# Attention output phase: the last row units move from Vector to GpSimd, and the closing group statistics are rebuilt from direct deviations with squares on Scalar

A Trainium2 kernel in raw Bass, reviewed for correctness before it was run.

## The reference

~~~python
import numpy as np
import jax
import jax.numpy as jnp
def _softmax(x, axis=-1):
    return jax.nn.softmax(x, axis=axis)
def _gelu(x):
    return jax.nn.gelu(x, approximate=True)
def _silu(x):
    return jax.nn.silu(x)
def _sigmoid(x):
    return jax.nn.sigmoid(x)
def _layernorm(x, axis=-1, eps=1e-05):
    m = jnp.mean(x, axis=axis, keepdims=True)
    v = jnp.var(x, axis=axis, keepdims=True)
    return (x - m) / jnp.sqrt(v + eps)
def _scatter_add(tgt, idx, src, axis=0):
    return tgt.at[idx].add(src)
def _segment_sum(src, seg, n):
    return jax.ops.segment_sum(src, seg, n)
kernel_name = 'mk_conv_preact_d2_conv_nhwc192_r2_d35baf'
def setup_inputs(seed: int=0):
    np.random.seed(seed)
    _w = jnp.asarray
    def _rec_inputs():
        import jax
        import jax.numpy as jnp
        _gk = jax.random.key(seed)
        x = -0.0002221 + 1 * jax.random.normal(jax.random.fold_in(_gk, 1), (2, 128, 128, 96), jnp.float32)
        return x
    x = _rec_inputs()
    def _L0_conv_setup():
        import jax, jax.numpy as jnp
        import numpy as np
        DN = ('NHWC', 'HWIO', 'NHWC')
        def _mdta(x, w_qkv, b_qkv, w_dw, b_dw, temperature, w_out, b_out):
            B, H, W, C = x.shape
            heads = temperature.shape[1]
            c = C // heads
            qkv = jax.lax.conv_general_dilated(x, w_qkv, (1, 1), 'SAME', dimension_numbers=DN) + b_qkv
            qkv = jax.lax.conv_general_dilated(qkv, w_dw, (1, 1), 'SAME', dimension_numbers=DN, feature_group_count=3 * C) + b_dw
            q, k, v = jnp.split(qkv, 3, axis=-1)
            def to_heads(t):
                return t.reshape(B, H * W, heads, c).transpose(0, 2, 3, 1)
            q, k, v = (to_heads(q), to_heads(k), to_heads(v))
            q = q / jnp.maximum(jnp.linalg.norm(q, axis=-1, keepdims=True), 1e-12)
            k = k / jnp.maximum(jnp.linalg.norm(k, axis=-1, keepdims=True), 1e-12)
            attn = jnp.einsum('bhcn,bhdn->bhcd', q, k) * temperature
            attn = jax.nn.softmax(attn, axis=-1)
            out = jnp.einsum('bhcd,bhdn->bhcn', attn, v)
            out = out.transpose(0, 3, 1, 2).reshape(B, H, W, C)
            out = jax.lax.conv_general_dilated(out, w_out, (1, 1), 'SAME', dimension_numbers=DN) + b_out
            return out
        key = jax.random.key(seed)
        ks = jax.random.split(key, 5)
        B, H, W, C = (2, 128, 128, 96)
        heads = 4
        x = jax.random.normal(ks[0], (B, H, W, C), dtype=jnp.float32)
        w_qkv = jax.random.normal(ks[1], (1, 1, C, 3 * C), dtype=jnp.float32) * 0.05
        b_qkv = jnp.zeros((3 * C,), dtype=jnp.float32)
        w_dw = jax.random.normal(ks[2], (3, 3, 1, 3 * C), dtype=jnp.float32) * 0.05
        b_dw = jnp.zeros((3 * C,), dtype=jnp.float32)
        temperature = jnp.ones((1, heads, 1, 1), dtype=jnp.float32)
        w_out = jax.random.normal(ks[3], (1, 1, C, C), dtype=jnp.float32) * 0.05
        b_out = jnp.zeros((C,), dtype=jnp.float32)
        return {'x': x, 'w_qkv': w_qkv, 'b_qkv': b_qkv, 'w_dw': w_dw, 'b_dw': b_dw, 'temperature': temperature, 'w_out': w_out, 'b_out': b_out}
    _L0_conv_all = _L0_conv_setup()
    _L0_conv_in = {k: v for k, v in _L0_conv_all.items() if k in ('w_qkv', 'b_qkv', 'w_dw', 'b_dw', 'temperature', 'w_out', 'b_out')}
    del _L0_conv_all
    def _L1_conv_setup():
        import jax, jax.numpy as jnp
        import numpy as np
        G = 16
        K = 3
        key = jax.random.key(seed)
        feature = jax.random.normal(key, (2, 64, 96, 96), dtype=jnp.float32)
        return {'feature': feature}
    _L1_conv_all = _L1_conv_setup()
    _L1_conv_in = {k: v for k, v in _L1_conv_all.items() if k in ()}
    del _L1_conv_all
    return {'x': x, 'L0_conv_w_qkv': _L0_conv_in['w_qkv'], 'L0_conv_b_qkv': _L0_conv_in['b_qkv'], 'L0_conv_w_dw': _L0_conv_in['w_dw'], 'L0_conv_b_dw': _L0_conv_in['b_dw'], 'L0_conv_temperature': _L0_conv_in['temperature'], 'L0_conv_w_out': _L0_conv_in['w_out'], 'L0_conv_b_out': _L0_conv_in['b_out']}
def reference(x, L0_conv_w_qkv, L0_conv_b_qkv, L0_conv_w_dw, L0_conv_b_dw, L0_conv_temperature, L0_conv_w_out, L0_conv_b_out):
    import jax
    import jax.numpy as jnp
    def _L0_conv_ref(x, w_qkv, b_qkv, w_dw, b_dw, temperature, w_out, b_out):
        import jax, jax.numpy as jnp
        import numpy as np
        DN = ('NHWC', 'HWIO', 'NHWC')
        def _mdta(x, w_qkv, b_qkv, w_dw, b_dw, temperature, w_out, b_out):
            B, H, W, C = x.shape
            heads = temperature.shape[1]
            c = C // heads
            qkv = jax.lax.conv_general_dilated(x, w_qkv, (1, 1), 'SAME', dimension_numbers=DN) + b_qkv
            qkv = jax.lax.conv_general_dilated(qkv, w_dw, (1, 1), 'SAME', dimension_numbers=DN, feature_group_count=3 * C) + b_dw
            q, k, v = jnp.split(qkv, 3, axis=-1)
            def to_heads(t):
                return t.reshape(B, H * W, heads, c).transpose(0, 2, 3, 1)
            q, k, v = (to_heads(q), to_heads(k), to_heads(v))
            q = q / jnp.maximum(jnp.linalg.norm(q, axis=-1, keepdims=True), 1e-12)
            k = k / jnp.maximum(jnp.linalg.norm(k, axis=-1, keepdims=True), 1e-12)
            attn = jnp.einsum('bhcn,bhdn->bhcd', q, k) * temperature
            attn = jax.nn.softmax(attn, axis=-1)
            out = jnp.einsum('bhcd,bhdn->bhcn', attn, v)
            out = out.transpose(0, 3, 1, 2).reshape(B, H, W, C)
            out = jax.lax.conv_general_dilated(out, w_out, (1, 1), 'SAME', dimension_numbers=DN) + b_out
            return out
        return _mdta(x, w_qkv, b_qkv, w_dw, b_dw, temperature, w_out, b_out)
    def _L1_conv_ref(feature):
        import jax, jax.numpy as jnp
        import numpy as np
        G = 16
        K = 3
        B, C, H, W = feature.shape
        Cg = C // G
        Hm, Wm = (H - K + 1, W - K + 1)
        L = Hm * Wm
        slices = [feature[:, :, ki:ki + Hm, kj:kj + Wm] for ki in range(K) for kj in range(K)]
        patches = jnp.stack(slices, axis=2)
        motif = patches.reshape(B, G, Cg * 9, L).reshape(B, G, 9, Cg, L)
        gram = jnp.einsum('bgjcl,bgjdl->bgjcd', motif, motif)
        sq = jnp.einsum('bgjcl,bgjcl->bgjc', motif, motif)
        d2 = sq[..., :, None] + sq[..., None, :] - 2.0 * gram
        eye = jnp.eye(Cg, dtype=bool)
        d2 = jnp.where(eye, jnp.inf, d2)
        nn_idx = jnp.argmin(d2, axis=-1)
        u_max = jnp.max(nn_idx, axis=-1)
        c_max = jnp.sum(nn_idx == u_max[..., None], axis=-1).astype(feature.dtype)
        motif_nn = jnp.take_along_axis(motif, u_max[..., None, None], axis=3)
        term = jnp.floor(motif * motif_nn * c_max[..., None, None] / Cg)
        batch_mask = (jnp.arange(B) != 0).astype(feature.dtype).reshape(B, 1, 1, 1, 1)
        out_ser = motif * batch_mask + term
        ser2 = out_ser.reshape(B, G, 9 * Cg, L).reshape(B, G, Cg, 9, Hm, Wm)
        out = jnp.zeros((B, G, Cg, H, W), feature.dtype)
        for k in range(K * K):
            ki, kj = (k // K, k % K)
            out = out.at[:, :, :, ki:ki + Hm, kj:kj + Wm].add(ser2[:, :, :, k])
        return out.reshape(B, C, H, W)
    def _gn(v, G=32, eps=1e-05):
        B_, H_, W_, C_ = v.shape
        g = v.reshape(B_, H_, W_, G, C_ // G)
        m = jnp.mean(g, axis=(1, 2, 4), keepdims=True)
        s = jnp.var(g, axis=(1, 2, 4), keepdims=True)
        return ((g - m) / jnp.sqrt(s + eps)).reshape(v.shape)
    def _ln_c(v, eps=1e-06):
        m = jnp.mean(v, axis=-1, keepdims=True)
        s = jnp.var(v, axis=-1, keepdims=True)
        return (v - m) / jnp.sqrt(s + eps)
    def _ln_t(v, eps=1e-05):
        m = jnp.mean(v, axis=-1, keepdims=True)
        s = jnp.var(v, axis=-1, keepdims=True)
        return (v - m) / jnp.sqrt(s + eps)
    def _to_tokens(v):
        B_, H_, W_, C_ = v.shape
        return v.reshape(B_, H_ * W_, C_)
    def _from_tokens(t, like):
        return t.reshape(like.shape)
    x = x + _L0_conv_ref(_gn(x), L0_conv_w_qkv, L0_conv_b_qkv, L0_conv_w_dw, L0_conv_b_dw, L0_conv_temperature, L0_conv_w_out, L0_conv_b_out)
    x = x + _L1_conv_ref(_gn(x))
    return x
_drawn_inputs = setup_inputs
def setup_inputs(seed=0):
    import zlib
    import numpy as np
    out = dict(_drawn_inputs(seed))
    spreads = {'L0_conv_b_qkv': (0.0, 0.289),
     'L0_conv_b_dw': (0.0, 0.1),
     'L0_conv_temperature': (1.0, 0.6),
     'L0_conv_b_out': (0.0, 0.1)}
    factors = {}
    for name, (base, spread) in spreads.items():
        noise = np.random.default_rng([zlib.crc32(name.encode()), seed]).standard_normal(out[name].shape)
        drawn = base * np.exp(spread * noise) if base else spread * noise
        out[name] = jnp.asarray(drawn.astype(out[name].dtype))
    for name, factor in factors.items():
        out[name] = (out[name] * factor).astype(out[name].dtype)
    return out
~~~

## The kernel before

This version passed the check below.

Parts that the change does not touch are left out, as marked.

~~~python
from contextlib import ExitStack
import concourse.bass as bass
from concourse import mybir
ALU = mybir.AluOpType
ACT = mybir.ActivationFunctionType
X = mybir.AxisListType.X
F32 = mybir.dt.float32
F16 = mybir.dt.float16
BF16 = mybir.dt.bfloat16
I32 = mybir.dt.int32
U32 = mybir.dt.uint32
P = 128
B, H, W, C = 2, 128, 128, 96
HEADS = 4
HC = C // HEADS
CV = C + 1
GN = 32
GC = C // GN
TAPS = [(dy, dx) for dy in range(3) for dx in range(3)]
WSCALE = 1024.0
PLANE = W * C
MG = 16
MC = 8
KK = 9
MR = MC * KK
HM, WM = W - 2, C - 2
ROUND = 1.5 * 2.0 ** 23
BIG = 1.0e30
TWO_ONES = 0x3C003C00
PADW = W + 2
XCR = C + 6
QROWS = 32
NQ = H // QROWS
CK = 3 * MC
CW = 5 * CK
HH = C // 2
SLOTS = 12
SLOT = 8 * PADW
WV = C + 64
V_TERMS = ((0, 2, ALU.subtract), (1, 2, ALU.add), (2, 1, ALU.subtract), (3, 1, ALU.subtract))
SLAB = 16
SLABS = H // SLAB
AHEAD_ROWS = 33
def first_row(i):
    return max(SLAB * i - 2, 0)
class Count:
# ... lines 47 to 52 left out
    def then_wait(self, ins):
        self.eng.wait_ge(self.sem, self.done(ins))
def chunk_stats(nc, img, row, stats, q, groups):
    for g in groups:
        last = nc.vector.bn_stats(stats[:, g, bass.ds(q, 1), :].rearrange("p a s -> p (a s)"),
                                  img[:, bass.ds(row, QROWS), GC * g:GC * g + GC])
    return last
def group_stats_local(nc, c, stats, part, dev):
# ... lines 61 to 64 left out
    c.then_wait(nc.vector.tensor_scalar(part[:, 0, :], part[:, 0, :], 0.5 / NQ, None, ALU.mult))
    c.then_wait(nc.vector.tensor_tensor(dev[:], m, part[:, 0, :].unsqueeze(2).to_broadcast([P, GN, 2 * NQ]),
                                        ALU.subtract))
    c.then_wait(nc.vector.tensor_tensor(dev[:], dev[:], dev[:], ALU.mult))
    c.then_wait(nc.vector.tensor_reduce(part[:, 2, :], dev[:], X, ALU.add))
    c.then_wait(nc.vector.scalar_tensor_tensor(part[:, 1, :], part[:, 2, :], float(QROWS * GC // 2),
                                               part[:, 1, :], ALU.mult, ALU.add))
    c.then_wait(nc.vector.tensor_scalar(part[:, 1, :], part[:, 1, :], 1.0 / (H * GC), None, ALU.mult))
def group_stats(nc, dve, c, stats, dev, part, ps, mom, ready, summed, rooted):
    group_stats_local(nc, c, stats, part, dev)
# ... lines 75 to 77 left out
    c.then_wait(nc.vector.tensor_copy(mom[:, 0, :], ps[:, 0, :]))
    c.then_wait(nc.vector.tensor_tensor(part[:, 0, :], part[:, 0, :], mom[:, 0, :], ALU.subtract))
    c.then_wait(nc.vector.tensor_tensor(part[:, 0, :], part[:, 0, :], part[:, 0, :], ALU.mult))
    c.then_wait(nc.vector.tensor_tensor(part[:, 1, :], part[:, 1, :], part[:, 0, :], ALU.add))
# ... lines 82 to 89 left out
def group_stats_root(nc, act, k, ps, mom, summed, rooted):
    act.wait_ge(summed, 2)
    nc.scalar.activation(mom[:, 1, :], ps[:, 1, :], ACT.Sqrt, bias=k["eps"][:, 0:1]).then_inc(rooted, 1)
def channel_moments(nc, dve, c, k, part, mom, mom_c, ps, ps_col, sems):
    group_stats(nc, dve, c, k["stats"], k["dev"], part, ps, mom, sems["stat_ready"], sems["stat_summed"],
                sems["stat_rooted"])
    c.then_wait(nc.vector.tensor_copy(mom_c[0:1].rearrange("p m (g j) -> p m g j", j=GC),
                                      mom[0:1].unsqueeze(3).to_broadcast([1, 2, GN, GC])))
    dve.sem_inc(sems["mom_row"], 1)
    dve.wait_ge(sems["mom_col"], 1)
    nc.vector.tensor_scalar(k["mom_t"][:, 0:1], ps_col[0:C, 0:1], -1.0, None, ALU.mult)
    c.then_wait(nc.vector.tensor_copy(k["mom_t"][:, 1:2], ps_col[0:C, 1:2]))
    dve.sem_inc(sems["mom_col"], 1)
def channel_moments_sums(nc, pe, k, part, mom_c, ps, ps_col, sems):
    group_stats_sums(nc, pe, k, part, ps, sems["stat_ready"], sems["stat_summed"])
    pe.wait_ge(sems["mom_row"], 1)
    for j in range(2):
        last = nc.tensor.matmul(ps_col[0:C, j:j + 1], mom_c[0:1, j, :], k["ident"][0:1, 0:1], start=True, stop=True)
    last.then_inc(sems["mom_col"], 1)
STACKS, STACKS_C = 4, 9
def stack_weights(eng, hi, lo, wa, wb, sem):
# ... lines 111 to 119 left out
def prepare(nc, k, ins, x, img, att_sems):
    BLOCK = 4 * C
    with ExitStack() as ctx:
        sb = lambda n, s, d: ctx.enter_context(nc.sbuf_tensor(n, s, d))
        psum = lambda n: ctx.enter_context(nc.psum_tensor(n, [P, 512], F32))
        sem = lambda n: ctx.enter_context(nc.semaphore(n))
# ... lines 126 to 153 left out
        IDENT, COMBINED, DIAG = 2, 6, 7
# ... lines 155 to 181 left out
        def _(pool):
# ... lines 183 to 193 left out
            nc.gpsimd.memset(k["group_planes"][:, :], 1.0).then_inc(zeroed, 1)
            pool.wait_ge(made, 2)
            tap = lambda u: half_dw[:, :, u:KK:3]
            nc.gpsimd.tensor_tensor(tap_sum[:], tap(0), tap(2), ALU.add).then_inc(zeroed, 1)
            pool.wait_ge(zeroed, 4)
            for i, op in ((1, ALU.add), (2, ALU.subtract)):
                nc.gpsimd.tensor_tensor(taps[:, :, 3 * i:3 * i + 3], tap_sum[:, 0:2], tap(1)[:, 0:2], op)
                nc.gpsimd.tensor_tensor(k["taps_v"][:, 3 * i:3 * i + 3], tap_sum[:, 2], tap(1)[:, 2], op
                                        ).then_inc(zeroed, 1)
            pool.wait_ge(zeroed, COMBINED)
            nc.gpsimd.tensor_tensor(diag_w[:, 1], k["ident"][0:C, 0:C].unsqueeze(1).to_broadcast([C, 12, C]),
                                    taps[:, 1, :].unsqueeze(2).to_broadcast([C, 12, C]), ALU.mult).then_inc(zeroed, 1)
            nc.gpsimd.tensor_tensor(v_bias[:, :], k["taps_v"][:, :], k["w_v"][:, C:CV].to_broadcast([C, 12]), ALU.mult
                                    ).then_inc(zeroed, 1)
            pool.wait_ge(zeroed, DIAG + 1)
            for i, op in ((1, ALU.add), (2, ALU.subtract)):
                at = 3 * i + 1
                nc.gpsimd.tensor_tensor(v_bias[:, at:at + 1], v_bias[:, at:at + 1], half_dw[:, 2, KK:KK + 1], op
                                        ).then_inc(zeroed, 1)
            pool.wait_ge(zeroed, DIAG + 3)
            for first in (C, C + 3):
                nc.gpsimd.tensor_copy(k["wv_c"][:, :, first:first + 3], v_bias[:].rearrange("p (i v) -> p i v", v=3))
            nc.gpsimd.memset(k["edge"][0:C, :], 0.0)
            nc.gpsimd.memset(ones_row[:, :], 0.0)
            nc.gpsimd.memset(edge_row[:, :], 0.0).then_inc(lined, 1)
            pool.wait_ge(lined, 1)
            nc.gpsimd.memset(ones_row[:, 0:SLOT].rearrange("p (j i x) -> p j i x", j=2, i=4)[:, :, 1, 1:W + 1], 2.0)
            nc.gpsimd.memset(k["last_row"][:], 0.0)
            nc.gpsimd.memset(edge_row[:, 1:W + 1], -1.0).then_inc(lined, 1)
            for j in range(6):
                h, g = divmod(j, 3)
                at = (slice(None), slice(4 * g, 4 * g + 4), slice(C * h, C * h + C))
                pool.wait_ge(rounded, j + 1)
                nc.gpsimd.tensor_tensor(wqk_lo[at], w_32[at], wqk_hi[at], ALU.subtract).then_inc(split, 1)
            pool.wait_ge(lined, 2)
            nc.gpsimd.memset(k["last_row"][:, 0, C + 1:C + 5:3], 0.5 * WSCALE)
            nc.gpsimd.memset(k["last_row"][:, 1, C + 1:C + 5:3], -0.5 * WSCALE)
# ... lines 231 to 242 left out
            nc.gpsimd.affine_select(k["group_planes"][:, :], k["group_planes"][:, :], [[1, P]],
                                    ALU.is_ge, 0.0, base=0, channel_multiplier=-MC).then_inc(lined, 1)
            pool.wait_ge(lined, 3)
            nc.gpsimd.affine_select(k["group_planes"][:, :], k["group_planes"][:, :], [[-1, P]],
                                    ALU.is_ge, 0.0, base=MC - 1, channel_multiplier=MC)
# ... lines 248 to 317 left out
                                        stop=(g != 1), skip_group_check=True)
                if g == 1:
                    for i in range(2):
                        last = nc.tensor.matmul(ps_w[j][0:CV, 3 * C * i:3 * C * i + C], last_c[:, :],
                                                b_mid[:, i, C * h:C * h + C], start=False, stop=True,
                                                skip_group_check=True)
                last.then_inc(folded, 1)
            channel_moments_sums(nc, pe, k, part, mom_c, sums, ps_col, att_sems)
ATT_SEMS = ("stat_ready", "stat_summed", "stat_rooted", "a_dve", "padded", "ones_in", "turned", "normed", "v0_made",
            "v_made", "hi_done", "lo_done", "mom_row", "mom_col", "conv_done", "s_made", "t_made", "d_made", "y_made",
            "qk_hi", "qk_lo", "gram_done", "gram_out", "att", "att_pe", "att_act", "wf_split", "pivot_in", "pivot_out",
            "outs", "o_s", "o_t", "o_a", "evac") \
    + ("rows_ready0", "rows_ready1", "parts_in0", "parts_in1", "parts_in2", "saved0", "saved1", "saved2", "saved3", "saved4",
       "dup_in0", "dup_in1", "dup_in2")
def attention(nc, b, k, x, img, shared, v_dram, x1_rows, x1_out, sems):
    UNITS = H // 4
    PAIRS = H // 2
    MOVES = 5
    AHEAD = 3
    RELOADS = 3
    AGAIN = list(range(16, UNITS - SLOTS)) + list(range(16))
    ORDER = list(range(24, UNITS)) + list(range(UNITS - SLOTS, 24)) + AGAIN
    CHUNKS = (3, 2, 0, 1)
    STRETCHES = ((0, 8),) + tuple((u, u + 2) for u in range(8, UNITS, 2))
    slot_out = [ORDER[n % SLOTS] % SLOTS for n in range(UNITS)]
    C2 = 2 * C
    with ExitStack() as ctx:
        sb = lambda n, s, d: ctx.enter_context(nc.sbuf_tensor(f"{n}{b}", s, d))
        psum = lambda n, s: ctx.enter_context(nc.psum_tensor(f"{n}{b}", s, F32))
# ... lines 347 to 354 left out
        side = sb("side", [P, 2, 2, C2], F32)
        td = sb("td", [P, 2, 2, C2], F32)
        y = sb("y_s", [P, 2, 2, C2], F32)
        qk = sb("qk", [P, 4, 2, 2 * C2], F16)
        gram = sb("gram", [C, 2, C2], F32)
        g_sum = sb("g_sum", [C, 2, C], F32)
        diag = sb("diag", [C, 2, C], F32)
        inv = sb("inv", [C, 3, 2], F32)
        sc = sb("sc", [HH, 2, HH], F32)
        small = sb("small", [HH, 5, 2], F32)
        probs = sb("probs", [HH, 2, C], F32)
        mix = sb("mix", [C, C], F32)
        dev_w = (y[:].rearrange("p s r o -> p (s r o)")[:, 0:20 * GN]
                 .rearrange("p (a g e) -> p a g e", a=2, g=GN))
        wfa, wfb = sb("wfa", [P, 12, C], F16), sb("wfb", [P, 12, C], F16)
        wfc = sb("wfc", [XCR, 4, C], F16)
        ps = [psum(f"ps_a{j}_", [P, 2, 512]) for j in range(2)]
        ps_g = psum("ps_g", [P, 512])
        ps_f = psum("ps_s", [P, 512])
        ps_s = ps_f[:, 0:2 * GN].rearrange("p (a g) -> p a g", g=GN)
        ps_w = psum("ps_w", [P, 2, 512])
        (stat_ready, stat_summed, stat_rooted, dve_own, padded, ones_in, turned, normed, v0_made, v_made, hi_done,
         lo_done, mom_row, mom_col, conv_done, s_made, t_made, d_made, y_made, qk_hi, qk_lo, gram_done, gram_out, att,
         att_pe, att_act, wf_split, pivot_in, pivot_out, outs, o_s, o_t, o_a, evac) = (sems[n] for n in ATT_SEMS[:34])
        rows_ready = [sems[f"rows_ready{j}"] for j in range(2)]
        parts_in = [sems[f"parts_in{j}"] for j in range(3)]
        dup_in = [sems[f"dup_in{j}"] for j in range(3)]
        SAVES = 4
        saved = [sems[f"saved{j}"] for j in range((UNITS - SLOTS) // SAVES)]
        spreads = [len(range(j, UNITS, 3)) for j in range(3)]
        in_slot = lambda t, s: t[:, s].rearrange("p i x -> p (i x)")
        flat = lambda t, u: in_slot(t, u % SLOTS)
        dram = lambda t, u: t[:, SLOT * u:SLOT * u + SLOT]
        def reloads_seen(m):
            r = (UNITS + m) % 3
            return 16 * MOVES * spreads[r] + 16 * RELOADS * (len(range(r, UNITS + m, 3)) - spreads[r])
        LINES = (1, 2, 0, 3)
        wide = (ps[1][:, 0, :], ps[1][:, 1, :], ps_w[:, 0, :], ps_w[:, 1, :])
        rest = (ps[0][:, 0, :], ps[0][:, 1, :], ps_g[:, :], ps_f[:, :])
        taps_of = lambda bank: bank[:, 0:3 * C].rearrange("p (t o) -> p t o", o=C)
        tail_of = lambda bank: bank[:, 3 * C:4 * C]
        PARTS = ((3, 32, 0, 32), (2, 32, 2, 32), (0, 32, 4, 32), (1, 16, 6, 16), (1, 16, 8, 16))
        rows_of = lambda u: slice(0 if u == 0 else 4 * u + 1, min(4 * u + 5, H))
        block = ctx.enter_context(nc.Block())
        @block.sync
        def _(sp):
            def load_stretch(j):
                if b == 0:
                    return
                if j >= 2:
                    sp.wait_ge(turned, STRETCHES[j - 2][1] + 1)
                rows = slice(rows_of(STRETCHES[j][0]).start, rows_of(STRETCHES[j][1] - 1).stop)
                sp.dma_start(img[:, rows, :], x[b][:, rows, :]).then_inc(rows_ready[j % 2], 16)
            def spread(u):
                sp.wait_ge(lo_done, u + 1)
# ... lines 410 to 426 left out
            sp.dma_start(xc[C:XCR].rearrange("p s i x -> p s (i x)"),
                         k["ones_v"][:, :].unsqueeze(1).to_broadcast([6, SLOTS, SLOT])).then_inc(ones_in, 16)
            sp.wait_ge(padded, 2)
            for u in range(AHEAD):
# ... lines 431 to 438 left out
            def store(j):
                q = CHUNKS[j]
                sp.wait_ge(evac, (j + 1) * (QROWS // 4))
                rows = slice(QROWS * q, QROWS * q + QROWS)
                sp.dma_start(x1_rows[:, QROWS * C * q:QROWS * C * (q + 1)],
                             img[:, rows, :].rearrange("p a c -> p (a c)")).then_inc(x1_out, 16)
            for m in range(len(AGAIN)):
                reload(m)
# ... lines 447 to 452 left out
        def _(pool):
# ... lines 454 to 459 left out
            def v_terms(u, which):
                at, out = 4 * (u % 4), vt[:, u % 2].rearrange("p (j i) x -> p i j x", i=4)
                row = lambda d: z[:, at + d:at + d + 3:2, :]
                if 0 in which:
                    if u == UNITS - 1:
                        nc.gpsimd.memset(z[:, at + 5, :], 0.0).then_inc(padded, 1)
                        pool.wait_ge(padded, 3)
                    pool.wait_ge(normed, u + 2)
                    if u >= 2:
                        pool.wait_ge(lo_done, u - 1)
                for i, (p_, q_, op) in enumerate(V_TERMS):
                    if i in which:
# ... lines 472 to 474 left out
            def even_sum(n):
                pool.wait_ge(s_made, n + 1)
                if n >= 2:
                    pool.wait_ge(y_made, n - 1)
                nc.gpsimd.tensor_tensor(td[:, n % 2, 0], side[:, n % 2, 0], side[:, n % 2, 1], ALU.add
                                        ).then_inc(t_made, 1)
            pool.wait_ge(padded, 2)
            for u in range(1, AHEAD + 1):
                v_terms(u, range(4))
            nc.gpsimd.memset(probs[:], 0.0)
            for n in range(PAIRS):
                even_sum(n)
                if n // 2 + 1 + AHEAD < UNITS:
                    v_terms(n // 2 + 1 + AHEAD, (0, 1) if n % 2 == 0 else (2, 3))
            for n in range(UNITS - 1):
                m = lambda j: side[:, n % 2, :, j * C:j * C + C]
                pool.wait_ge(o_s, n + 1)
                if n >= 2:
                    pool.wait_ge(evac, n - 1)
                nc.gpsimd.tensor_tensor(td[:, n % 2, :, 0:C], m(0), m(1), ALU.add)
                nc.gpsimd.tensor_tensor(td[:, n % 2, :, C:C2], m(0), m(1), ALU.subtract).then_inc(o_t, 1)
        @block.vector
        def _(dve):
            c = Count(dve, dve_own)
            dve.wait_ge(padded, 1)
            def first_terms():
                dve.wait_ge(normed, 2)
                out = vt[:, 0].rearrange("p (j i) x -> p i j x", i=4)
                for i, (p_, q_, op) in enumerate(V_TERMS):
                    last = nc.vector.tensor_tensor(out[:, i], z[:, p_:p_ + 3:2, :], z[:, q_:q_ + 3:2, :], op)
                last.then_inc(v0_made, 1)
            def low_part(u):
                dve.wait_ge(hi_done, u + 1)
                if u >= 3:
# ... lines 509 to 512 left out
            def rows_out(n):
                s = n % 2
                dve.wait_ge(s_made, n + 1)
                nc.vector.tensor_tensor(td[:, s, 1], ps[s][:, 1, 0:C2], side[:, s, 1], ALU.subtract).then_inc(d_made, 1)
                dve.wait_ge(d_made, n + 1)
                dve.wait_ge(t_made, n + 1)
# ... lines 519 to 587 left out
            c.then_wait(nc.vector.tensor_tensor(g_sum[:], both(ps[0]), g_sum[:], ALU.add))
            c.then_wait(nc.vector.tensor_tensor(diag[:], g_sum[:], k["ident"][0:C, 0:C].unsqueeze(1)
                                                .to_broadcast([C, 2, C]), ALU.mult))
            c.then_wait(nc.vector.tensor_reduce(inv[:, 0, :], diag[:], X, ALU.add))
# ... lines 592 to 595 left out
            nc.vector.tensor_tensor(small[:, 0, :], inv[0:HH, 2, :], k["temp"][:, :], ALU.mult)
            c.then_wait(nc.vector.tensor_tensor(g_sum[:], g_sum[:], inv[:, 2, :].unsqueeze(2).to_broadcast([C, 2, C]),
                                                ALU.mult))
            dve.sem_inc(att, 1)
# ... lines 600 to 623 left out
            def outer_rows(n):
                dve.wait_ge(outs, 2 * n + 2)
                rows = img[:, 4 * ORDER[n]:4 * ORDER[n] + 4, :].rearrange("p (j r) c -> p j (r c)", j=2)
                nc.vector.scalar_tensor_tensor(rows, ps[n % 2][:, 0, 0:2 * C2].rearrange("p (j r) -> p j r", j=2), 1.0 / WSCALE, rows, ALU.mult, ALU.add
                                               ).then_inc(o_a, 1)
            def inner_rows(n):
                if n < UNITS - 1:
                    dve.wait_ge(o_t, n + 1)
                else:
                    m = lambda j: side[:, n % 2, :, j * C:j * C + C]
                    dve.wait_ge(o_s, n + 1)
                    nc.vector.tensor_tensor(td[:, n % 2, :, 0:C], m(0), m(1), ALU.add)
                    c.then_wait(nc.vector.tensor_tensor(td[:, n % 2, :, C:C2], m(0), m(1), ALU.subtract))
                dve.wait_ge(o_a, n + 1)
                rows = img[:, 4 * ORDER[n]:4 * ORDER[n] + 4, :].rearrange("p (j r) c -> p j (r c)", j=2)
                nc.vector.tensor_tensor(rows, rows, td[:, n % 2], ALU.add).then_inc(evac, 1)
            stat = lambda j: k["stats"][:, :, j, :].rearrange("p g (e s) -> p g e s", s=3)
            def part_stats(j, groups):
                q, rows = PARTS[j][:2]
                row = QROWS * q + (QROWS - rows if j == len(PARTS) - 1 else 0)
                for g in groups:
                    last = nc.vector.bn_stats(k["stats"][:, g, j, :], img[:, row:row + rows, GC * g:GC * g + GC])
                return last
            def part_sums(j, parts=1):
                e, rows = PARTS[j][2:]
                of, slots = slice(e, e + 2 * parts), k["stats"][:, :, j:j + parts, :]
                each = lambda v: slots.rearrange("p g q (e s) -> p g (q e) s", s=3)[:, :, :, v]
                about = k["pivot"][:, :].unsqueeze(2).to_broadcast([P, GN, 2 * parts])
                c.then_wait(nc.vector.tensor_tensor(dev_w[:, 0, :, of], each(1), about, ALU.subtract))
                c.then_wait(nc.vector.tensor_tensor(dev_w[:, 1, :, of], dev_w[:, 0, :, of], dev_w[:, 0, :, of],
                                                    ALU.mult))
                if rows == QROWS:
                    nc.vector.tensor_scalar(dev_w[:, 0, :, of], dev_w[:, 0, :, of], 2.0, None, ALU.mult)
                c.then_wait(nc.vector.scalar_tensor_tensor(dev_w[:, 1, :, of], dev_w[:, 1, :, of],
                                                           float(rows * GC // 2), each(2), ALU.mult, ALU.add))
            def first_sums():
                c.then_wait(nc.vector.tensor_reduce(k["sums"][:, 0], dev_w[:, :, :, 0:6], X, ALU.add))
            def pivot_sum():
                c.then_wait(nc.vector.tensor_tensor(part[:, :], stat(0)[:, :, 0, 1], stat(0)[:, :, 1, 1], ALU.add))
                dve.sem_inc(pivot_in, 1)
            def pivot_copy():
                dve.wait_ge(pivot_out, 1)
                c.then_wait(nc.vector.tensor_scalar(k["pivot"][:, :], ps_s[:, 0, :], 0.5, None, ALU.mult))
            def share(n, first, steps, j):
                i = n - first
                if 0 <= i < steps:
                    groups = range(GN * i // steps, GN * (i + 1) // steps)
                    if i == 0:
                        dve.wait_ge(evac, min(first, 8 * (j + 1)))
                    last = part_stats(j, groups)
                    if i == steps - 1:
                        c.then_wait(last)
            for n in range(UNITS):
                outer_rows(n)
                if n > 0:
                    inner_rows(n - 1)
                share(n, 8, 8, 0)
                share(n, 16, 6, 1)
                share(n, 24, 5, 2)
                share(n, 28, 4, 3)
                if n == 16:
                    pivot_sum()
                if n == 18:
                    pivot_copy()
                if n == 20:
                    part_sums(0)
                if n == 22:
                    part_sums(1)
                if n == 29:
                    part_sums(2)
                if n == 30:
                    first_sums()
            inner_rows(UNITS - 1)
            dve.wait_ge(evac, UNITS)
            c.then_wait(part_stats(4, range(GN)))
            part_sums(3, 2)
            c.then_wait(nc.vector.tensor_reduce(k["sums"][:, 1], dev_w[:, :, :, 6:10], X, ALU.add))
        @block.scalar
        def _(act):
            def high(u):
                if u == 0:
                    act.wait_ge(v0_made, 1)
                else:
                    act.wait_ge(v_made, u)
                if u >= SLOTS:
                    act.wait_ge(conv_done, 4 * (u - SLOTS) + 4)
                    act.wait_ge(saved[(u - SLOTS) // SAVES], 16 * 3 * SAVES)
                nc.scalar.activation(xa[0:C, u % SLOTS, :, 1:W + 1], vt[:, u % 2], ACT.Identity, scale=mom_t[:, 1:2]
                                     ).then_inc(hi_done, 1)
# ... lines 713 to 734 left out
            def qk_high(n):
                act.wait_ge(y_made, n + 1)
                if n >= 4:
                    act.wait_ge(gram_done, n - 3)
                nc.scalar.activation(qk[:, n % 4, :, 0:C2], y[:, n % 2], ACT.Copy).then_inc(qk_hi, 1)
            def lay_out(t):
                i, d = divmod(t, 3)
# ... lines 742 to 780 left out
            for r, i in enumerate(LINES):
                taps = slice(3 * i, 3 * i + 3)
                act.wait_ge(att_pe, 4 + r)
                nc.scalar.activation(wfa[:, taps, :], taps_of(wide[i]), ACT.Copy).then_inc(att_act, 1)
                nc.scalar.activation(wfb[C:P, taps, :], taps_of(rest[i])[C:P], ACT.Copy).then_inc(att_act, 1)
                nc.scalar.activation(wfc[:, i, :], tail_of(rest[i])[0:XCR], ACT.Copy).then_inc(att_act, 1)
            for n in range(UNITS):
                act.wait_ge(outs, 2 * n + 1)
                if n >= 2:
                    act.wait_ge(o_t, n - 1)
                nc.scalar.activation(side[:, n % 2, :, 0:C2], ps[n % 2][:, 1, 0:2 * C2].rearrange("p (j r) -> p j r", j=2), ACT.Copy, scale=1.0 / WSCALE
                                     ).then_inc(o_s, 1)
        @block.tensor
        def _(pe):
            def rows_in(u):
                if b > 0:
                    j = sum(u >= end for _, end in STRETCHES)
                    pe.wait_ge(rows_ready[j % 2], 16 * (j // 2 + 1))
            def turn(u):
                rows_in(u)
                if u >= 2:
                    pe.wait_ge(normed, u)
                elif u == 1:
                    pe.wait_ge(normed, 1)
                for r in range(3 if u == UNITS - 1 else 4):
# ... lines 806 to 821 left out
            PLACE = ((0, 0), (1, 0), (1, 1), (0, 1))
            INNER, OUTER = (1, 2), (0, 3)
# ... lines 824 to 843 left out
            rows_in(0)
            nc.tensor.transpose(ps_w[0:C, 1, 0:W], img[:, 0, :], k["ident"][:, :]).then_inc(turned, 1)
            turn(0)
            nc.tensor.matmul(ps_g[0:C, 0:2 * C2], k["zeros"][:, 0:C], k["zeros"][:, 0:2 * C2], start=True,
# ... lines 848 to 854 left out
            LAG = 2
# ... lines 856 to 922 left out
GRAM_SEMS = ("m_ready", "m_summed", "m_rooted", "m_dve", "m_set_up", "m_normed", "m_hi", "m_lo", "turned_h", "turned_l",
             "out_h", "out_l", "chunk_done", "f_out", "grams_out", "post_pe", "post_act", "picks", "picks_spread",
             "pick_pe", "grams_out2", "next_in", "next_stats", "lo_first", "sum_done", "sum_out0", "sum_out1")
def motif_grams(nc, b, k, img, shared, fc_ahead, x_after, f_dram, x1_rows, x1_out, att_sems, sems):
    CHUNK = 24
    COLS = CHUNK + 2
    PIECE = 12
    PIECES = C // PIECE
    HALF = PIECE // 2
    UNITS = C // 2
    PER_PIECE = PIECE // 2
    PER_CHUNK = CHUNK // 2
    SHARES = 9
    BLOCKS = 31
    XP = W + 2
    TCOLS = MG * COLS * CK
    LAG = 2
    with ExitStack() as ctx:
        sb = lambda n, s, d: ctx.enter_context(nc.sbuf_tensor(f"{n}{b}", s, d))
# ... lines 942 to 968 left out
        bank = [ctx.enter_context(nc.psum_tensor(f"ps_m{j}_{b}", [P, 512], F32)) for j in range(8)]
# ... lines 970 to 974 left out
        SUM_ROWS, SUM_PART = 8, 16
        NORM_EVERY = 6 if b == 0 else 3
        SUM_FIRST = UNITS - 2 * (H // SUM_ROWS) + 1
        PER = 6
# ... lines 979 to 1038 left out
        def _(act):
# ... lines 1040 to 1066 left out
            for j in (0, 2):
                act.wait_ge(chunk_done, C // CHUNK + j // 2)
                nc.scalar.activation(g_half[:, 4 * j:4 * j + 4, :], acc[j][0:CW, 0:4 * CW]
                                     .rearrange("p (g r) -> p g r", r=CW), ACT.Copy
                                     ).then_inc(gram_out2 if j == 2 else gram_out, 1)
            for j in range(3):
                n = min(PER, MG - PER * j)
# ... lines 1074 to 1078 left out
        def _(pe):
# ... lines 1080 to 1090 left out
            def turn(u):
                if u == 0:
                    pe.wait_ge(set_up, 4 if b == 0 else 13)
                if u < PER_PIECE and u % (PER_PIECE // 2) == 0:
                    pe.wait_ge(hi_done, u // (PER_PIECE // 2) + 1)
# ... lines 1096 to 1166 left out
            for g in range(MG):
                if g in (0, 8):
                    pe.wait_ge(gram_out if g == 0 else gram_out2, 2)
                for j in range(3):
                    last = nc.tensor.matmul(ps_t[g // PER][0:MR, (g % PER) * MR:(g % PER) * MR + MR],
# ... lines 1172 to 1189 left out
            pe.wait_ge(pick_pe, 2)
            nc.tensor.transpose(ps_a[1][0:MG, 0:MR], mn[:, :], k["ident"][0:MR, 0:MR]).then_inc(post_pe, 1)
            pe.wait_ge(picks, 1)
            nc.tensor.matmul(ps_s[:, 0:3 * KK], k["group_planes"][:, :],
                             block_picks[:].rearrange("g v j -> g (v j)"), start=True, stop=True
                             ).then_inc(picks_spread, 1)
        @block.vector
        def _(dve):
            c = Count(dve, own)
            dve.sem_inc(ready, 1)
            dve.wait_ge(summed, 1)
            per = 1.0 / (H * GC)
            c.then_wait(nc.vector.tensor_scalar(part[:, 0, :], sums()[:, 0, :], 24.0 * per, None, ALU.mult))
            c.then_wait(nc.vector.tensor_tensor(part[:, 2, :], part[:, 0, :], part[:, 0, :], ALU.mult))
            c.then_wait(nc.vector.scalar_tensor_tensor(part[:, 1, :], sums()[:, 1, :], per, part[:, 2, :], ALU.mult,
                                                       ALU.subtract))
            dve.sem_inc(ready, 1)
            nc.vector.tensor_tensor(mom[:, 0, :], part[:, 0, :], k["pivot"][:, :], ALU.add)
            dve.wait_ge(rooted, 1)
            if b > 0:
                c.then_wait(nc.vector.tensor_copy(std[:, :], mom[:, 1, :]))
            c.then_wait(nc.vector.reciprocal(mom[:, 1, :], mom[:, 1, :]))
            def norm_half(h):
                for g in range(2 * h, 2 * h + 2):
                    fg = img[:, :, GC * g:GC * g + GC]
# ... lines 1215 to 1217 left out
            def low_first(h):
                dve.wait_ge(hi_done, h + 1)
                cols = slice(HALF * h, HALF * h + HALF)
                nc.vector.tensor_tensor(split[0][:, 1, 0:W, cols], img[:, :, cols], split[0][:, 0, 0:W, cols],
                                        ALU.subtract).then_inc(lo_first, 1)
            def norm(j):
                for g in range(PIECE // GC * j, PIECE // GC * (j + 1)):
# ... lines 1225 to 1245 left out
            def own_gains():
                dve.wait_ge(set_up, 9)
                by_group = lambda t: t.rearrange("p r (g j) -> p r g j", j=GC)
                nc.vector.tensor_tensor(by_group(gain[:]), by_group(own_w[:]),
                                        std[:, :].unsqueeze(1).unsqueeze(3).to_broadcast([P, 3, GN, GC]), ALU.add)
                c.then_wait(nc.vector.tensor_copy(mean_c[:, :].rearrange("p (g j) -> p g j", j=GC),
                                                  mom[:, 0, :].unsqueeze(2).to_broadcast([P, GN, GC])))
            def sum_rows(t):
# ... lines 1254 to 1289 left out
            for j in (1, 3):
                dve.wait_ge(chunk_done, C // CHUNK + j // 2)
                nc.vector.tensor_copy(g_half[:, 4 * j:4 * j + 4, :], acc[j][0:CW, 0:4 * CW]
                                      .rearrange("p (g r) -> p g r", r=CW)).then_inc(gram_out2 if j == 3 else gram_out, 1)
            for j in range(3):
                n = min(PER, MG - PER * j)
# ... lines 1296 to 1308 left out
            c.then_wait(nc.vector.scalar_tensor_tensor(
                d2[:], blk[:], -2.0, ps_a[0][0:MR, 0:MG * MC].rearrange("p (g d) -> p g d", d=MC), ALU.mult, ALU.add))
            c.then_wait(nc.vector.tensor_reduce(mn[:, :], d2[:], X, ALU.min))
            c.then_wait(nc.vector.tensor_tensor(d2[:], d2[:], mn[:, :].unsqueeze(2).to_broadcast([MR, MG, MC]),
                                                ALU.is_equal))
            c.then_wait(nc.vector.tensor_tensor(tmp[:], iota8, d2[:], ALU.mult))
            c.then_wait(nc.vector.tensor_reduce(mn[:, :], tmp[:], X, ALU.min))
            dve.sem_inc(pick_pe, 1)
            dve.wait_ge(post_pe, 8)
# ... lines 1318 to 1328 left out
            c.then_wait(nc.vector.tensor_tensor(ge, u, jj_less, ALU.is_ge))
            c.then_wait(nc.vector.scalar_tensor_tensor(ku, ge, -float(KK), t1, ALU.mult, ALU.add))
            nc.vector.scalar_tensor_tensor(cu, ge, -1.0, jj, ALU.add, ALU.add)
            c.then_wait(nc.vector.tensor_scalar(t2, ku, 3.0, None, ALU.is_ge))
            c.then_wait(nc.vector.scalar_tensor_tensor(kui, ku, 6.0, t2, ALU.is_ge, ALU.add))
            c.then_wait(nc.vector.scalar_tensor_tensor(in_plane, kui, float(C - 3), ku, ALU.mult, ALU.add))
            dve.sem_inc(picks, 1)
            dve.wait_ge(picks_spread, 1)
# ... lines 1337 to 1341 left out
def motif_terms(nc, b, k, x, room, shared, fc_ahead, f_dram, out, gram_sems, att_sems):
    R = SLAB
    N = SLABS
    SLOTS = 4
    OUTS = 2
    NR = R + 2
    BR = 4
    HALF = NR // 2
    PRODS, RNDS = 4, 3
    with ExitStack() as ctx:
        sb = lambda n, s, d: ctx.enter_context(nc.sbuf_tensor(f"{n}{b}", s, d))
        sem = lambda n: ctx.enter_context(nc.semaphore(f"{n}{b}"))
# ... lines 1354 to 1368 left out
        acc = [ctx.enter_context(nc.psum_tensor(f"acc{s}_{b}", [P, R // BR, 512], F32)) for s in range(2)]
# ... lines 1370 to 1378 left out
        LAST = (N - 2, N - 1)
# ... lines 1380 to 1479 left out
        def _(dve):
# ... lines 1481 to 1502 left out
            LAG = 2
# ... lines 1504 to 1563 left out
def build(nc, x, w_qkv, b_qkv, w_dw, b_dw, temperature, w_out, b_out, out):
    f_dram = [nc.dram_tensor(f"f_planes{b}", (H, PLANE), F32).ap() for b in range(B)]
    v_dram = [[nc.dram_tensor(f"v_{n}{b}", (r, (H // 4 - SLOTS) * SLOT), F16).ap() for n, r in (("a", P), ("b", P), ("c", C))]
# ... lines 1567 to 1569 left out
    with ExitStack() as ctx:
        sb = lambda n, s, d: ctx.enter_context(nc.sbuf_tensor(n, s, d))
# ... lines 1572 to 1592 left out
        x1_out = ctx.enter_context(nc.semaphore("x1_out"))
        gram_sems = {n: ctx.enter_context(nc.semaphore(n)) for n in GRAM_SEMS}
        att_sems = {n: ctx.enter_context(nc.semaphore(n)) for n in ATT_SEMS}
        fc_ahead = ctx.enter_context(nc.semaphore("fc_ahead"))
        shared = sb("shared", [P, SLOTS * SLOT], F16)
        held = ExitStack()
        img = held.enter_context(nc.sbuf_tensor("img0", [P, H, C], F32))
        prepare(nc, k, ins, x, img, att_sems)
        for b in range(B):
# ... lines 1602 to 1605 left out
            img = held.enter_context(nc.sbuf_tensor(f"img{b + 1}", [P, H, C], F32)) if b + 1 < B else None
            motif_terms(nc, b, k, x, img, shared, fc_ahead, f_dram[b], out, gram_sems, att_sems)
_INS = ["x", "L0_conv_w_qkv", "L0_conv_b_qkv", "L0_conv_w_dw", "L0_conv_b_dw", "L0_conv_temperature",
        "L0_conv_w_out", "L0_conv_b_out"]
def kernel(**inputs):
# ... lines 1611 to 1616 left out
    for name in _INS:
        a = np.ascontiguousarray(inputs[name])
        arrays[f"in_{name}"] = a
        args.append(nc.dram_tensor(f"in_{name}", a.shape, my.dt.from_np(a.dtype), kind="ExternalInput").ap())
    out = nc.dram_tensor("out_0", (B, H, W, C), F32, kind="ExternalOutput").ap()
# ... lines 1622 to 1625 left out
~~~

## The change

The change shortens the end of the attention phase. For units 23 to 30 of the output order, GpSimd adds the inner rows into `img` itself, which frees Vector for the group-norm statistics. `bn_stats` covers everything up to the last eight rows. The last two units are summed directly as deviations from the pivot, with squares taken on Scalar and an XY reduction on Vector. Every partial mean is now scaled by its own count, so the later phase multiplies by `per` alone.

~~~diff
--- before.py
+++ after.py
@@ -3,8 +3,9 @@
 from concourse import mybir
 ALU = mybir.AluOpType
 ACT = mybir.ActivationFunctionType
 X = mybir.AxisListType.X
+XY = mybir.AxisListType.XY
 F32 = mybir.dt.float32
 F16 = mybir.dt.float16
 BF16 = mybir.dt.bfloat16
 I32 = mybir.dt.int32
@@ -326,9 +327,9 @@
 ATT_SEMS = ("stat_ready", "stat_summed", "stat_rooted", "a_dve", "padded", "ones_in", "turned", "normed", "v0_made",
             "v_made", "hi_done", "lo_done", "mom_row", "mom_col", "conv_done", "s_made", "t_made", "d_made", "y_made",
             "qk_hi", "qk_lo", "gram_done", "gram_out", "att", "att_pe", "att_act", "wf_split", "pivot_in", "pivot_out",
             "outs", "o_s", "o_t", "o_a", "evac") \
-    + ("rows_ready0", "rows_ready1", "parts_in0", "parts_in1", "parts_in2", "saved0", "saved1", "saved2", "saved3", "saved4",
+    + ("pool_rows", "tail_dev", "tail_sq", "rows_ready0", "rows_ready1", "parts_in0", "parts_in1", "parts_in2", "saved0", "saved1", "saved2", "saved3", "saved4",
        "dup_in0", "dup_in1", "dup_in2")
 def attention(nc, b, k, x, img, shared, v_dram, x1_rows, x1_out, sems):
     UNITS = H // 4
     PAIRS = H // 2
@@ -363,10 +364,12 @@
         sc = sb("sc", [HH, 2, HH], F32)
         small = sb("small", [HH, 5, 2], F32)
         probs = sb("probs", [HH, 2, C], F32)
         mix = sb("mix", [C, C], F32)
-        dev_w = (y[:].rearrange("p s r o -> p (s r o)")[:, 0:20 * GN]
+        dev_w = (y[:].rearrange("p s r o -> p (s r o)")[:, 0:24 * GN]
                  .rearrange("p (a g e) -> p a g e", a=2, g=GN))
+        tail_rows = (qk[:].rearrange("p n r o -> p (n r o)").bitcast(F32)
+                     .rearrange("p (i v r c) -> p i v r c", i=2, v=2, r=4))
         wfa, wfb = sb("wfa", [P, 12, C], F16), sb("wfb", [P, 12, C], F16)
         wfc = sb("wfc", [XCR, 4, C], F16)
         ps = [psum(f"ps_a{j}_", [P, 2, 512]) for j in range(2)]
         ps_g = psum("ps_g", [P, 512])
@@ -375,8 +378,11 @@
         ps_w = psum("ps_w", [P, 2, 512])
         (stat_ready, stat_summed, stat_rooted, dve_own, padded, ones_in, turned, normed, v0_made, v_made, hi_done,
          lo_done, mom_row, mom_col, conv_done, s_made, t_made, d_made, y_made, qk_hi, qk_lo, gram_done, gram_out, att,
          att_pe, att_act, wf_split, pivot_in, pivot_out, outs, o_s, o_t, o_a, evac) = (sems[n] for n in ATT_SEMS[:34])
+        pool_rows, tail_dev, tail_sq = (sems[n] for n in ("pool_rows", "tail_dev", "tail_sq"))
+        BY_POOL = range(UNITS - 9, UNITS - 1)
+        TAIL = (UNITS - 2, UNITS - 1)
         rows_ready = [sems[f"rows_ready{j}"] for j in range(2)]
         parts_in = [sems[f"parts_in{j}"] for j in range(3)]
         dup_in = [sems[f"dup_in{j}"] for j in range(3)]
         SAVES = 4
@@ -392,9 +398,9 @@
         wide = (ps[1][:, 0, :], ps[1][:, 1, :], ps_w[:, 0, :], ps_w[:, 1, :])
         rest = (ps[0][:, 0, :], ps[0][:, 1, :], ps_g[:, :], ps_f[:, :])
         taps_of = lambda bank: bank[:, 0:3 * C].rearrange("p (t o) -> p t o", o=C)
         tail_of = lambda bank: bank[:, 3 * C:4 * C]
-        PARTS = ((3, 32, 0, 32), (2, 32, 2, 32), (0, 32, 4, 32), (1, 16, 6, 16), (1, 16, 8, 16))
+        PARTS = ((3, 32, 0, 32), (2, 32, 2, 32), (0, 32, 4, 32), (1, 16, 6, 16), (1, 8, 8, 8))
         rows_of = lambda u: slice(0 if u == 0 else 4 * u + 1, min(4 * u + 5, H))
         block = ctx.enter_context(nc.Block())
         @block.sync
         def _(sp):
@@ -489,11 +495,18 @@
             for n in range(UNITS - 1):
                 m = lambda j: side[:, n % 2, :, j * C:j * C + C]
                 pool.wait_ge(o_s, n + 1)
                 if n >= 2:
-                    pool.wait_ge(evac, n - 1)
+                    pool.wait_ge(evac, min(n - 1, BY_POOL[0]))
+                if n - 2 in BY_POOL:
+                    pool.wait_ge(pool_rows, n - 1 - BY_POOL[0])
                 nc.gpsimd.tensor_tensor(td[:, n % 2, :, 0:C], m(0), m(1), ALU.add)
                 nc.gpsimd.tensor_tensor(td[:, n % 2, :, C:C2], m(0), m(1), ALU.subtract).then_inc(o_t, 1)
+                if n in BY_POOL:
+                    pool.wait_ge(o_a, n + 1)
+                    pool.wait_ge(o_t, n + 1)
+                    rows = img[:, 4 * ORDER[n]:4 * ORDER[n] + 4, :].rearrange("p (j r) c -> p j (r c)", j=2)
+                    nc.gpsimd.tensor_tensor(rows, rows, td[:, n % 2], ALU.add).then_inc(pool_rows, 1)
         @block.vector
         def _(dve):
             c = Count(dve, dve_own)
             dve.wait_ge(padded, 1)
@@ -639,9 +652,9 @@
                 nc.vector.tensor_tensor(rows, rows, td[:, n % 2], ALU.add).then_inc(evac, 1)
             stat = lambda j: k["stats"][:, :, j, :].rearrange("p g (e s) -> p g e s", s=3)
             def part_stats(j, groups):
                 q, rows = PARTS[j][:2]
-                row = QROWS * q + (QROWS - rows if j == len(PARTS) - 1 else 0)
+                row = QROWS * q + (16 if j == len(PARTS) - 1 else 0)
                 for g in groups:
                     last = nc.vector.bn_stats(k["stats"][:, g, j, :], img[:, row:row + rows, GC * g:GC * g + GC])
                 return last
             def part_sums(j, parts=1):
@@ -651,10 +664,9 @@
                 about = k["pivot"][:, :].unsqueeze(2).to_broadcast([P, GN, 2 * parts])
                 c.then_wait(nc.vector.tensor_tensor(dev_w[:, 0, :, of], each(1), about, ALU.subtract))
                 c.then_wait(nc.vector.tensor_tensor(dev_w[:, 1, :, of], dev_w[:, 0, :, of], dev_w[:, 0, :, of],
                                                     ALU.mult))
-                if rows == QROWS:
-                    nc.vector.tensor_scalar(dev_w[:, 0, :, of], dev_w[:, 0, :, of], 2.0, None, ALU.mult)
+                nc.vector.tensor_scalar(dev_w[:, 0, :, of], dev_w[:, 0, :, of], float(rows * GC // 2), None, ALU.mult)
                 c.then_wait(nc.vector.scalar_tensor_tensor(dev_w[:, 1, :, of], dev_w[:, 1, :, of],
                                                            float(rows * GC // 2), each(2), ALU.mult, ALU.add))
             def first_sums():
                 c.then_wait(nc.vector.tensor_reduce(k["sums"][:, 0], dev_w[:, :, :, 0:6], X, ALU.add))
@@ -668,37 +680,61 @@
                 i = n - first
                 if 0 <= i < steps:
                     groups = range(GN * i // steps, GN * (i + 1) // steps)
                     if i == 0:
-                        dve.wait_ge(evac, min(first, 8 * (j + 1)))
+                        need = (8, 16, 24, 28, 30)[j]
+                        if need > BY_POOL[0]:
+                            dve.wait_ge(pool_rows, need - BY_POOL[0])
+                        else:
+                            dve.wait_ge(evac, need)
                     last = part_stats(j, groups)
                     if i == steps - 1:
                         c.then_wait(last)
             for n in range(UNITS):
                 outer_rows(n)
-                if n > 0:
+                if n > 0 and n - 1 not in BY_POOL:
                     inner_rows(n - 1)
                 share(n, 8, 8, 0)
                 share(n, 16, 6, 1)
-                share(n, 24, 5, 2)
-                share(n, 28, 4, 3)
+                share(n, 24, 4, 2)
+                share(n, 28, 3, 3)
+                share(n, 31, 1, 4)
                 if n == 16:
                     pivot_sum()
                 if n == 18:
                     pivot_copy()
                 if n == 20:
                     part_sums(0)
                 if n == 22:
                     part_sums(1)
-                if n == 29:
+                if n == 28:
                     part_sums(2)
                 if n == 30:
                     first_sums()
+            part_sums(3)
+            part_sums(4)
+            by_group = lambda t: t.rearrange("p r (g j) -> p g r j", j=GC)
+            about = k["pivot"][:, :].unsqueeze(1).unsqueeze(3).to_broadcast([P, 4, GN, GC])
+            def tail_deviation(i):
+                n = TAIL[i]
+                if i == 0:
+                    dve.wait_ge(pool_rows, len(BY_POOL))
+                else:
+                    dve.wait_ge(evac, BY_POOL[0] + 1)
+                c.then_wait(nc.vector.tensor_tensor(
+                    tail_rows[:, i, 0].rearrange("p r (g j) -> p r g j", j=GC),
+                    img[:, 4 * ORDER[n]:4 * ORDER[n] + 4, :].rearrange("p r (g j) -> p r g j", j=GC), about,
+                    ALU.subtract))
+                dve.sem_inc(tail_dev, 1)
+                nc.vector.tensor_reduce(dev_w[:, 0, :, 10 + i], by_group(tail_rows[:, i, 0]), XY, ALU.add)
+            tail_deviation(0)
             inner_rows(UNITS - 1)
-            dve.wait_ge(evac, UNITS)
-            c.then_wait(part_stats(4, range(GN)))
-            part_sums(3, 2)
-            c.then_wait(nc.vector.tensor_reduce(k["sums"][:, 1], dev_w[:, :, :, 6:10], X, ALU.add))
+            tail_deviation(1)
+            for i in range(2):
+                dve.wait_ge(tail_sq, i + 1)
+                last = nc.vector.tensor_reduce(dev_w[:, 1, :, 10 + i], by_group(tail_rows[:, i, 1]), XY, ALU.add)
+            c.then_wait(last)
+            c.then_wait(nc.vector.tensor_reduce(k["sums"][:, 1], dev_w[:, :, :, 6:12], X, ALU.add))
         @block.scalar
         def _(act):
             def high(u):
                 if u == 0:
@@ -789,8 +825,11 @@
                 if n >= 2:
                     act.wait_ge(o_t, n - 1)
                 nc.scalar.activation(side[:, n % 2, :, 0:C2], ps[n % 2][:, 1, 0:2 * C2].rearrange("p (j r) -> p j r", j=2), ACT.Copy, scale=1.0 / WSCALE
                                      ).then_inc(o_s, 1)
+            for i in range(2):
+                act.wait_ge(tail_dev, i + 1)
+                nc.scalar.activation(tail_rows[:, i, 1], tail_rows[:, i, 0], ACT.Square).then_inc(tail_sq, 1)
         @block.tensor
         def _(pe):
             def rows_in(u):
                 if b > 0:
@@ -1198,9 +1237,9 @@
             c = Count(dve, own)
             dve.sem_inc(ready, 1)
             dve.wait_ge(summed, 1)
             per = 1.0 / (H * GC)
-            c.then_wait(nc.vector.tensor_scalar(part[:, 0, :], sums()[:, 0, :], 24.0 * per, None, ALU.mult))
+            c.then_wait(nc.vector.tensor_scalar(part[:, 0, :], sums()[:, 0, :], per, None, ALU.mult))
             c.then_wait(nc.vector.tensor_tensor(part[:, 2, :], part[:, 0, :], part[:, 0, :], ALU.mult))
             c.then_wait(nc.vector.scalar_tensor_tensor(part[:, 1, :], sums()[:, 1, :], per, part[:, 2, :], ALU.mult,
                                                        ALU.subtract))
             dve.sem_inc(ready, 1)
~~~

## The check

The check is the build for the chip, then a run in the instruction-level simulator with its race detector on. The run must end, and the outputs must be finite and agree with the reference within bounds. The ways it can end:

A. it passes
B. a data race: two accesses to the same memory (SBUF, PSUM or DRAM) that nothing orders, a PSUM bank conflict among them
C. a semaphore race: a wait that different increments can meet, or an increment or clear that is not ordered with a wait and can change what the wait sees
D. deadlock or hang: instructions wait on each other for ever, whether the build finds the cycle, the simulator stops, or the run times out
E. NaN or inf turns up in an output or on the way
F. wrong values: finite, but they differ from the reference by more than the check allows
G. a read of memory that was never written or still holds another tile's data, or an access out of bounds
H. the build refuses the kernel: no space, an operand or instruction that the hardware rules do not allow, or a check of the builder such as low-precision accumulation
I. the chip stops the program with an error

## The review, before the run

Constants: UNITS = 32, `BY_POOL` = 23..30, `TAIL` = (30, 31). ORDER[16..23] is units 0..7 (rows 0..31), ORDER[24..27] is rows 32..47, ORDER[28..29] is rows 48..55, and ORDER[30..31] is rows 56..63.

**`img`, chunk 0 statistics (least trusted).** `share(n, 24, 4, 2)` has `bn_stats` read rows 0..31. Vector's `inner_rows` writes n = 16..22 of these and GpSimd writes n = 23. The old wait was `evac >= 24`, which also covered Vector's own writes. Now `need = 24 > 23`, so the only wait is `dve.wait_ge(pool_rows, 1)`.

- GpSimd's n = 23 trip waits `evac >= min(22, 23) = 22`, which covers `inner_rows(0..21)`.
- It also waits `o_a >= 24`, that is `outer_rows(23)`. Vector issues that before `inner_rows(22)`.
- `inner_rows(22)` raises `evac` to 23. The first GpSimd wait for 23 is at n = 24, after `pool_rows` has reached 1.
- Between `inner_rows(22)` and the first `bn_stats`, Vector issues only `outer_rows(24)`. Its `outs >= 50` wait comes from PE reusing `ps[0]`, which by buffer reuse needs about `o_a >= 23`. No `Count` wait falls between.

So rows 24..27 are written by `inner_rows(22)` and read by `bn_stats` with no semaphore between them. The Trainium skill's VectorE page says program order and DRAIN do not make a same-engine read-after-write safe, although it measured that one intervening op removed the stale read. This code guards even distant same-engine pairs: `inner_rows` waits on Vector's own `o_a`, and `Count.then_wait` is everywhere. A detector that orders by semaphores will report this pair. The missing wait is `evac >= 23`.

**`evac` totals.** Increments fall from 32 to 24 (n = 0..22 and 31). `store(j)` still waits `(j + 1) * 8`. `store(2)` is met late but safely, because `inner_rows(31)` follows the `pool_rows >= 8` wait. `store(3)` would need 32 and never get it. Its call is in lines not shown. If it is called, SP hangs, but at the end of the phase, after the read above.

**Other `img` waits.** Part 3 needs `pool_rows >= 5` (n ≤ 27) and part 4 needs 7 (n ≤ 29). Both hold, and GpSimd's `o_a` wait covers the outer rows. Tail 0 waits 8, and tail 1 waits `evac >= 24`. Safe.

**`td`.** GpSimd at n = 24 waits `evac >= 23`. From n = 25 it waits `pool_rows >= n - 24`, which is its own add at n - 2. `inner_rows(31)` overwrites slot 1 after `pool_rows >= 8`. Safe.

**`side`.** Scalar still waits `o_t >= n - 1`, and both GpSimd reads precede that increment. Safe.

**`tail_rows` over `qk`.** 3072 F16 values are 1536 F32, equal to 2·2·4·96. The gram reads finish before the output phase. `tail_dev` orders deviation to square, and `tail_sq` orders square to reduction. Safe.

**`dev_w` over `y`.** 24·32 = 768 fills `y` exactly. Columns 0..9 come from parts and 10, 11 from the tail; each is written before the reduction that reads it. No unwritten read.

**Shapes.** `by_group` gives [P, 32, 4, 3] and XY leaves [P, 32]. The `about` broadcast has three free dims, as in `own_gains`. Safe.

**Semaphores.** The new names come after the first 34, so `ATT_SEMS[:34]` is unchanged. `pool_rows`, `tail_dev` and `tail_sq` each have one incrementing engine. No ambiguous wait.

**Numerics.** Counts are `rows * GC // 2` = 48, 24 and 12 per half. The deviation is squared before it is scaled, and 32·3 + 16 + 8 + 4 + 4 = 128 rows. Dropping 24 from `24.0 * per` matches.

Chances: A 0.14, B 0.53, C 0.02, D 0.24, E 0.01, F 0.02, G 0.01, H 0.02, I 0.01.

Forecast: B

## The result

The version failed with a data race.

~~~text
RaceCondition: Single-core race (core 0)
READ(img0) without proper synchronization with prior op WRITE(img0) which is DVE instruction #548, but this READ is only synchronized with DVE instructions through #547.
Prior Instruction I-2483 : DVE TensorTensor wait:S[o_a]>=23 out=[dt.float32@img0_set+2304:[[12288, 128], [1, 384]]] in=[dt.float32@img0_set+2304:[[12288, 128], [1, 384]], dt.float32@td0_set:[[768, 128], [1, 384]]] op=AluOpType.add  update:S[evac]++1
Current Instruction I-2487 : DVE BNStats wait:S[pool_rows]>=1 out=[dt.float32@stats_set+12:[[960, 128], [1, 6]]] in=[dt.float32@img0_set:[[12288, 128], [96, 32], [1, 3]]] 
~~~

## The repair

A later version passed the same check. Against the failing version:

~~~diff
--- before.py
+++ after.py
@@ -374,19 +374,19 @@
         ps = [psum(f"ps_a{j}_", [P, 2, 512]) for j in range(2)]
         ps_g = psum("ps_g", [P, 512])
         ps_f = psum("ps_s", [P, 512])
         ps_s = ps_f[:, 0:2 * GN].rearrange("p (a g) -> p a g", g=GN)
         ps_w = psum("ps_w", [P, 2, 512])
         (stat_ready, stat_summed, stat_rooted, dve_own, padded, ones_in, turned, normed, v0_made, v_made, hi_done,
          lo_done, mom_row, mom_col, conv_done, s_made, t_made, d_made, y_made, qk_hi, qk_lo, gram_done, gram_out, att,
          att_pe, att_act, wf_split, pivot_in, pivot_out, outs, o_s, o_t, o_a, evac) = (sems[n] for n in ATT_SEMS[:34])
         pool_rows, tail_dev, tail_sq = (sems[n] for n in ("pool_rows", "tail_dev", "tail_sq"))
-        BY_POOL = range(UNITS - 9, UNITS - 1)
+        BY_POOL = range(UNITS - 8, UNITS - 1)
         TAIL = (UNITS - 2, UNITS - 1)
         rows_ready = [sems[f"rows_ready{j}"] for j in range(2)]
         parts_in = [sems[f"parts_in{j}"] for j in range(3)]
         dup_in = [sems[f"dup_in{j}"] for j in range(3)]
         SAVES = 4
         saved = [sems[f"saved{j}"] for j in range((UNITS - SLOTS) // SAVES)]
         spreads = [len(range(j, UNITS, 3)) for j in range(3)]
         in_slot = lambda t, s: t[:, s].rearrange("p i x -> p (i x)")
         flat = lambda t, u: in_slot(t, u % SLOTS)
@@ -438,19 +438,21 @@
             for u in range(UNITS):
                 if u % 2 == 0 and u // 2 + 1 < len(STRETCHES):
                     load_stretch(u // 2 + 1)
                 if u + AHEAD < UNITS:
                     spread(u + AHEAD)
                 if u < UNITS - SLOTS:
                     save(u)
             def store(j):
                 q = CHUNKS[j]
-                sp.wait_ge(evac, (j + 1) * (QROWS // 4))
+                sp.wait_ge(evac, min((j + 1) * (QROWS // 4), BY_POOL[0] + 1))
+                if j == NQ - 1:
+                    sp.wait_ge(pool_rows, len(BY_POOL))
                 rows = slice(QROWS * q, QROWS * q + QROWS)
                 sp.dma_start(x1_rows[:, QROWS * C * q:QROWS * C * (q + 1)],
                              img[:, rows, :].rearrange("p a c -> p (a c)")).then_inc(x1_out, 16)
             for m in range(len(AGAIN)):
                 reload(m)
                 if m % 8 == 7 and b == 0:
                     store(m // 8)
             if b == 0:
                 for j in range(len(AGAIN) // 8, NQ):
~~~

## Which parts matter

Each of these was run through the same check:

- only the part of the repair at lines 383 to 383 (from `BY_POOL = range(UNITS - 9, UNITS - 1)`) of the failing version: deadlocked ("DeadlockException: Deadlock detected! / simulate(): machine quiescent with 5 timeline(s) still parked — deadlock: /   core 0 I-8021: parked on SemWait { wait: SyncWait { sync_type: semaphore, id: 97, ant_name: Some("barrier_Pool_Activation_PE_DVE_SP_release"), wait_mode: sem_ge_imm, wait_value: Some(1), wait_reg: None }, receive_overhead_ns: 4 }")
- only the part of the repair at lines 447 to 447 (from `sp.wait_ge(evac, (j + 1) * (QROWS // 4))`) of the failing version: failed with a data race, as before

## Why

**The fault.** When units moved to GpSimd, the wait in `share` switched from `evac` to `pool_rows`. For one statistics chunk the value waited for on `pool_rows` does not cover Vector's last write.

`BY_POOL = range(UNITS - 9, UNITS - 1)` is positions 23 to 30 of `ORDER`. `share(n, 24, 4, 2)` reads image rows 0 to 31, which are the units ORDER[16] to ORDER[23]. Vector's `inner_rows` finishes n = 16 to 22 and GpSimd finishes n = 23. In `share`, `need` is 24 and `BY_POOL[0]` is 23, so `if need > BY_POOL[0]:` picks `dve.wait_ge(pool_rows, need - BY_POOL[0])`, which is `pool_rows >= 1`. No wait on `evac` remains on that branch.

**What `pool_rows >= 1` proves.** GpSimd's trip n = 23 waits `evac >= min(22, 23) = 22`, so it has seen `inner_rows(0)` to `inner_rows(21)`. It also waits `o_a >= 24`, which is `outer_rows(23)`. Vector's order is `outer_rows(23)`, `inner_rows(22)`, `outer_rows(24)`, then the first `bn_stats`. The chain therefore ends one instruction short of `inner_rows(22)`.

**The tool message.** The prior write starts at element 2304, which is 24 · 96, and covers 384 elements: rows 24 to 27, unit 6, which is ORDER[22]. Its `wait:S[o_a]>=23` is `inner_rows(22)`. The read has `wait:S[pool_rows]>=1` and covers rows 0 to 31. "Only synchronized with DVE instructions through #547", against #548 for the write, fits `outer_rows(23)` being the last proven one.

Only this chunk is exposed. GpSimd's n = 24 trip waits `evac >= 23`, so any wait for `pool_rows >= 2` also carries `inner_rows(22)`.

**The repair.** `BY_POOL = range(UNITS - 8, UNITS - 1)` starts at 24. Now `need = 24` is not greater than 24, so `share` takes `dve.wait_ge(evac, need)`. Vector does `inner_rows(23)` itself, before the statistics, and `evac >= 24` covers every inner add into rows 0 to 31. This is a true ordering on the writer's own completion. The boundary between the engines now falls on the chunk boundary.

That line alone ended in a deadlock, and the change in `store` alone left the race as before. So line 383 removes the race, and the `store` lines have nothing to do with it.

**The second fault.** The `store` lines cure something the race hid. With line 383 alone, `evac` is raised by `inner_rows(0)` to `inner_rows(23)` and by `inner_rows(31)`: 25 in all. The old `store(3)` waits for `(3 + 1) * 8 = 32`. In the failing version the total is 24, so the same wait was already unreachable there.

In code order SP reaches that wait after its last reloads, ahead of the end of the block. The other engines run their attention code to the end and reach the barrier. SP never arrives, so the release never comes. The printed part of the message shows only a wait on the barrier's release, with five timelines parked. That SP is the one held at `evac`, and that the other engines ran to the end of the block, is inferred from the counts and the code.

The repaired `store(3)` waits `evac >= 25` and `pool_rows >= 7`, and both totals are reached.

**Not settled.** A smaller cure for the race would keep position 23 of `ORDER` on GpSimd and have `share` also wait `evac >= 23` there (not run). It would still need the `store` change.

## On a chip

The skill's VectorE page says a same-engine read after a write without a semaphore can read stale data, but it also measured that one intervening Vector op removes this, and `outer_rows(24)` lies between the two here. Whether these rows would be read stale is therefore not shown. The unreachable `evac` wait in `store(3)` would hang on a chip too, by the counts in the code.

## The review in hindsight

The review named the cause and chose the right letter. The deciding step was to ask what `pool_rows >= 1` proves: "GpSimd's n = 23 trip waits `evac >= min(22, 23) = 22`", followed by placing `inner_rows(22)` after `outer_rows(23)` in Vector's order. That gave the exact pair, rows 24 to 27 against the first `bn_stats`, which the tool then reported. It also checked that no `Count` wait fell between.

It found the second fault as well: "`store(3)` would need 32 and never get it". It placed that later than the race, which fits the race being reported first and the deadlock appearing once line 383 alone was repaired. It left open whether `store(3)` is called, since that call stood in lines left out.

Its proposed wait, "The missing wait is `evac >= 23`", is a different cure from the one used and has not been run.

## What to carry to other kernels

When part of a loop's writes moves to another engine with its own semaphore, check every reader whose range straddles the handover: it needs proof of both writers, and a wait on the new semaphore proves the new writer's own write and, of the old writer's work, no more than what had reached the new writer through its waits before that write. Program order on Vector did not satisfy the race detector here for a write and a later read. Recount the old semaphore's total too and compare it with every remaining wait, because a first failure can hide a wait that can no longer be met.
